# A change to a kernel

A Trainium2 kernel in raw Bass. Each change is traced through the code before it is run; then its result is given, and at the end why.

## The inputs

The reference program's inputs, by name, type and shape:

~~~text
L0_attn_a_x: float32 [16, 512, 256]
L0_attn_a_Wq: float32 [256, 256]
L0_attn_a_bq: float32 [256]
L0_attn_a_Wk: float32 [256, 256]
L0_attn_a_bk: float32 [256]
L0_attn_a_Wv: float32 [256, 256]
L0_attn_a_bv: float32 [256]
L0_attn_a_phase_bias: float32 [256]
L0_attn_b_hormone_vectors: float32 [2, 64]
L0_attn_b_norm_w: float32 [256]
L0_attn_b_in_proj_w: float32 [256, 1024]
L0_attn_b_conv_w: float32 [512, 4]
L0_attn_b_conv_b: float32 [512]
L0_attn_b_x_proj_w: float32 [512, 96]
L0_attn_b_dt_proj_w: float32 [64, 512]
L0_attn_b_dt_proj_b: float32 [512]
L0_attn_b_A_log: float32 [512, 16]
L0_attn_b_D: float32 [512]
L0_attn_b_out_proj_w: float32 [512, 256]
L0_ffn_expert_weights: float32 [2048, 2]
L0_ffn_expert_indices: int32 [2048, 2]
L0_ffn_w1_A: float32 [512, 256]
L0_ffn_w1_B: float32 [512, 1024]
L0_ffn_w2_A: float32 [512, 1024]
L0_ffn_w2_B: float32 [512, 256]
~~~

## The kernel

This version passes the check below. Parts that the changes do not touch are left out, as marked.

~~~python
import concourse.bass as bass
from concourse import mybir
from contextlib import ExitStack
import math
import numpy as np
F32 = mybir.dt.float32
I32 = mybir.dt.int32
F32R = mybir.dt.float32r
ALU = mybir.AluOpType
ACT = mybir.ActivationFunctionType
P = 128
EPS = 1e-5
# ... lines 13 to 15 left out
    def has(self, o):
        return not isinstance(self.base, int) or 0 <= 2 * self.base + self.j + o < self.items
# ... lines 18 to 25 left out
def run_steps(eng, emit, items, ahead, after=0):
# ... lines 27 to 34 left out
def attention(nc, x, wqkT, wvT, bqk, bv, phase, inv_wl, ident, x1):
    NB, S, D = x.shape
    TT, KT = S // P, D // P
# ... lines 38 to 42 left out
    with ExitStack() as ctx:
        def sb(name, shape, dt=F32):
            return ctx.enter_context(nc.sbuf_tensor("a_" + name, shape, dt))
        def sem(name):
            return ctx.enter_context(nc.semaphore("a_" + name))
# ... lines 48 to 80 left out
        ring = [ctx.enter_context(nc.psum_tensor(f"a_ring{r}", [P, 512], F32)) for r in range(2)]
# ... lines 82 to 110 left out
        def rows(t, b):
# ... lines 112 to 156 left out
        def _(dve):
# ... lines 158 to 168 left out
            def emit(st):
# ... lines 170 to 175 left out
                if st.has(1):
# ... lines 177 to 193 left out
                    nc.vector.scalar_tensor_tensor(out=rest[:, :, :], in0=turns[:, :, :], scalar=-C1,
                                                   in1=theta[:, :, :], op0=ALU.mult,
                                                   op1=ALU.add).then_inc(reduced, 1)
                    dve.wait_ge(reduced, 5 * b + 3)
                    nc.vector.scalar_tensor_tensor(out=rest[:, :, :], in0=turns[:, :, :], scalar=-C2,
                                                   in1=rest[:, :, :], op0=ALU.mult,
                                                   op1=ALU.add).then_inc(reduced, 1)
# ... lines 201 to 204 left out
                if st.has(2):
# ... lines 206 to 212 left out
                    for k in range(KT):
                        dve.wait_ge(xT_high, KT * b + k + 1)
                        nc.vector.tensor_tensor(xT_lo[h][:, k, :], ps_t[k][:, :], xT_hi[h][:, k, :].bitcast(F32),
                                                ALU.subtract).then_inc(xT_copied, 1)
                if st.has(3):
# ... lines 218 to 226 left out
                    nc.vector.tensor_scalar(var_eps[h][:, :], mv[h][:, :, 1], EPS, None,
                                            ALU.add).then_inc(var_done, 1)
# ... lines 229 to 358 left out
AXIS = mybir.AxisListType
ROUTE = {}
def expert_ffn(nc, tag, x, weights, indices, experts, w1aT, w1b, w2aT, w2b, ident):
    D = x.shape[2]
    TOK, TOPK = weights.shape
    ER, FF = w1b.shape
    E = experts.shape[1]
    R = ER // E
    TS = 256
    HS = TS // P
    NT, KT, FT = TOK // P, D // P, FF // P
    NC = TOPK * NT
    MT = (TOK * TOPK + E * (TS - 1)) // TS
    NH = MT * HS
    QF = FT // 2
# ... lines 374 to 389 stand in the diff
        def sb(name, shape, dt=F32):
            return ctx.enter_context(nc.sbuf_tensor(tag + name, shape, dt))
        def sem(name):
            held.append(nc.alloc_semaphore(tag + name))
            return held[-1]
        def psum(name, shape):
            return ctx.enter_context(nc.psum_tensor(tag + name, shape, F32))
# ... lines 397 to 403 stand in the diff
        w_2a = sb("w_2a", [P, FT, ER])
        w_2b = sb("w_2b", [P, E, D])
        neg_half = sb("neg_half", [P, HS])
        ps_up = [psum(f"ps_up{q}", [P, QF, TS]) for q in range(2)]
        ps_t = psum("ps_t", [P, KT, TS])
        ps_a = psum("ps_a", [P, 2, TS])
        ps_c = psum("ps_c", [P, 2, TS])
        ps_y = psum("ps_y", [P, HS, D])
        r_loaded = sem("r_loaded")
# ... lines 413 to 416 left out
        x_loaded = sem("x_loaded")
# ... lines 418 to 422 left out
        a_full, a_high, a_ready = sem("a_full"), sem("a_high"), sem("a_ready")
# ... lines 424 to 430 stand in the diff
        def load_weights(sp):
# ... lines 432 to 444 left out
        r_stored = sem("r_stored")
        if first:
            with ExitStack() as one:
                r_step, r_pairs, r_list = (sem(n) for n in ("r_step", "r_pairs", "r_list"))
                def rt(name, shape, dt=F32):
                    return one.enter_context(nc.sbuf_tensor(tag + "r_" + name, shape, dt))
                ex_sb = rt("experts", [P, E])
                g_i = rt("g_i", [P, NT, TOPK], I32)
                g_f = rt("g_f", [P, NT, TOPK])
                hit = rt("hit", [P, TOPK, NT, E])
                ones = rt("ones", [P, P])
                zero_first = rt("zero_first", [P, E, NC])
                run = rt("run", [P, P])
                before_p = rt("before_p", [P, P])
                count = rt("count", [P, E, NC])
                upto = rt("upto", [P, E, NC])
                tiles = rt("tiles", [P, E])
                ends = rt("ends", [P, E])
                base = rt("base", [P, E])
                place_e = rt("place_e", [P, NC, E])
                place = rt("place", [P, NC])
                row_hi = rt("row_hi", [P, NC])
                row_lo = rt("row_lo", [P, NC])
                column = rt("column", [P, 1])
                is_lo = rt("is_lo", [P, NC, P], F32R)
                is_hi = rt("is_hi", [P, NC, NH])
# ... lines 471 to 476 stand in the diff
                @block.sync
                def _(sp):
                    sp.dma_start(g_i[:, :, :], indices.rearrange("(t p) k -> p t k", p=P)).then_inc(r_loaded, 16)
                    sp.dma_start(ex_sb[:, :], experts).then_inc(r_loaded, 16)
                    sp.dma_start(id_sb[:, :], ident).then_inc(r_loaded, 16)
# ... lines 482 to 488 stand in the diff
                    nc.vector.memset(ones[:, :], 1.0).then_inc(r_step, 1)
# ... lines 490 to 492 left out
                    dve.wait_ge(r_loaded, 48)
                    nc.vector.tensor_copy(g_f[:, :, :], g_i[:, :, :]).then_inc(r_step, 1)
                    nc.vector.tensor_tensor_scan(run[:, :], ones[:, :], id_sb[:, :], 0.0, ALU.mult,
                                                 ALU.add).then_inc(r_step, 1)
                    dve.wait_ge(r_step, 5)
                    nc.vector.tensor_tensor(before_p[:, :], run[:, :], id_sb[:, :], ALU.subtract).then_inc(r_step, 1)
                    for k in range(TOPK):
                        nc.vector.tensor_tensor(hit[:, k, :, :], ex_sb[:, :].unsqueeze(1).to_broadcast([P, NT, E]),
                                                g_f[:, :, k:k + 1].to_broadcast([P, NT, E]),
                                                ALU.is_equal).then_inc(r_step, 1)
                    dve.wait_ge(r_step, 8)
                    nc.vector.tensor_tensor_scan(run[:, :], ones[:, :], ones[:, :], -1.0, ALU.mult,
                                                 ALU.add).then_inc(r_step, 1)
                    dve.wait_ge(r_pairs, 2)
                    nc.vector.tensor_copy(count[:, :, :], ps_c[:, 0, 0:NC * E].rearrange("p (c e) -> p e c", e=E))\
                        .then_inc(r_step, 1)
                    dve.wait_ge(r_step, 10)
                    nc.vector.tensor_tensor_scan(upto[:, :, :].rearrange("p e c -> p (e c)"),
                                                 zero_first[:, :, :].rearrange("p e c -> p (e c)"),
                                                 count[:, :, :].rearrange("p e c -> p (e c)"), 0.0, ALU.mult,
                                                 ALU.add).then_inc(r_step, 1)
                    dve.wait_ge(r_step, 11)
                    nc.vector.tensor_scalar(tiles[:, :], upto[:, :, NC - 1], 1.0 / TS, 0.5 - 0.5 / TS,
                                            ALU.mult, ALU.add).then_inc(r_step, 1)
                    dve.wait_ge(r_step, 12)
                    nc.vector.tensor_scalar(tiles[:, :], tiles[:, :], MAGIC, None, ALU.add).then_inc(r_step, 1)
                    dve.wait_ge(r_step, 13)
                    nc.vector.tensor_scalar(tiles[:, :], tiles[:, :], MAGIC, None, ALU.subtract).then_inc(r_step, 1)
                    dve.wait_ge(r_step, 14)
                    nc.vector.tensor_tensor_scan(ends[:, :], ones[:, 0:E], tiles[:, :], 0.0, ALU.mult,
                                                 ALU.add).then_inc(r_step, 1)
# ... lines 524 to 526 left out
                    nc.vector.tensor_tensor(base[:, :], ends[:, :], tiles[:, :], ALU.subtract).then_inc(r_step, 1)
                    nc.vector.tensor_tensor(place_e[:, :, :], upto[:, :, :].rearrange("p e c -> p c e"),
                                            ps_a[:, 0, 0:NC * E].rearrange("p (c e) -> p c e", e=E),
                                            ALU.add).then_inc(r_step, 1)
                    dve.wait_ge(r_step, 17)
                    nc.vector.tensor_scalar(base[:, :], base[:, :], float(TS), None, ALU.mult).then_inc(r_step, 1)
                    dve.wait_ge(r_step, 19)
                    nc.vector.tensor_tensor(place_e[:, :, :], place_e[:, :, :],
                                            base[:, :].unsqueeze(1).to_broadcast([P, NC, E]),
                                            ALU.add).then_inc(r_step, 1)
                    dve.wait_ge(r_step, 20)
                    nc.vector.tensor_tensor(place_e[:, :, :], place_e[:, :, :],
                                            hit[:, :, :, :].rearrange("p k t e -> p (k t) e"),
                                            ALU.mult).then_inc(r_step, 1)
                    dve.wait_ge(r_step, 21)
                    nc.vector.tensor_reduce(place[:, :], place_e[:, :, :], AXIS.X, ALU.add).then_inc(r_step, 1)
                    dve.wait_ge(r_pairs, 3)
                    nc.vector.tensor_copy(column[:, :], ps_t[:, 0, 0:1]).then_inc(r_step, 1)
# ... lines 545 to 551 stand in the diff
                    nc.vector.tensor_scalar(row_hi[:, :], row_hi[:, :], MAGIC, None, ALU.subtract).then_inc(r_step, 1)
                    dve.wait_ge(r_step, 26)
                    nc.vector.scalar_tensor_tensor(out=row_lo[:, :], in0=row_hi[:, :], scalar=-float(P),
                                                   in1=place[:, :], op0=ALU.mult, op1=ALU.add).then_inc(r_step, 1)
                    nc.vector.tensor_tensor(is_hi[:, :, :], run[:, 0:NH].unsqueeze(1).to_broadcast([P, NC, NH]),
                                            row_hi[:, :].unsqueeze(2).to_broadcast([P, NC, NH]),
                                            ALU.is_equal).then_inc(r_step, 1)
                    dve.wait_ge(r_step, 28)
# ... lines 560 to 587 stand in the diff
                    pairs = hit[:, :, :, :].rearrange("p k t e -> p (k t e)")
                    nc.tensor.matmul(ps_a[:, 0, 0:NC * E], before_p[:, :], pairs, start=True,
                                     stop=True).then_inc(r_pairs, 1)
                    nc.tensor.matmul(ps_c[:, 0, 0:NC * E], ones[:, :], pairs, start=True,
# ... lines 592 to 598 stand in the diff
                                               stop=(c == NC - 1))
                    ins.then_inc(r_pairs, 1)
        if not first:
            x_all = sb("x_all", [P, NT, D])
            y_back = sb("y_back", [P, NC, D])
# ... lines 604 to 607 left out
        xg = [sb(f"xg{r}", [P, HS, D]) for r in range(XR)]
        xn = [sb(f"xn{r}", [P, HS, D]) for r in range(2)]
        stats = sb("stats", [P, HS, 6])
        mv = [sb(f"mv{r}", [P, HS, 2]) for r in range(2)]
        var_eps = [sb(f"var_eps{r}", [P, HS]) for r in range(2)]
        rstd = [sb(f"rstd{r}", [P, HS]) for r in range(2)]
        xT = [sb(f"xT{r}", [P, KT, TS]) for r in range(2)]
# ... lines 615 to 643 stand in the diff
            sp.wait_ge(stored, 16 * NT)
        @block.gpsimd
        def _(pool):
            def fetch(j):
                if j >= XR:
                    pool.wait_ge(xn_ready, j - XR + 1)
                for h in range(HS):
                    n = HS * j + h
                    nc.gpsimd.indirect_dma_start(xg[j % XR][:, h, :], None, xf,
                                                 bass.IndirectOffsetOnAxis(slots[:, n:n + 1], 0))\
                        .then_inc(x_got[j % XR], 16)
            def power(j):
                r = j % 2
                pool.wait_ge(eps_added, j + 1)
# ... lines 658 to 675 stand in the diff
            fetch(0)
            fetch(1)
            power(0)
            power(1)
# ... lines 680 to 703 stand in the diff
            def measure(j):
                r = j % 2
                dve.wait_ge(x_got[j % XR], 16 * HS * (j // XR + 1))
                if j >= 2:
                    dve.wait_ge(rstd_done, j - 1)
                for h in range(HS):
                    nc.vector.bn_stats(stats[:, h, :], xg[j % XR][:, h, :])
                dve.drain()
                for h in range(HS):
# ... lines 713 to 715 left out
                nc.vector.tensor_scalar(var_eps[r][:, :], mv[r][:, :, 1], EPS, None, ALU.add).then_inc(eps_added, 1)
# ... lines 717 to 730 left out
            def low(j):
                dve.wait_ge(a_high, j + 1)
                nc.vector.tensor_tensor(a_split[j % 2][:, 1, :], ps_a[:, j % 2, :],
                                        a_split[j % 2][:, 0, :].bitcast(F32), ALU.subtract).then_inc(a_ready, 1)
# ... lines 735 to 739 left out
            def split(j):
# ... lines 741 to 744 left out
                nc.vector.tensor_tensor(s_lo[j % 2][:, :], w_1b[:, bass.ds(e, 1), :, :].rearrange("p a q f -> p (a q f)"),
                                        s_hi[j % 2][:, :].bitcast(F32), ALU.subtract).then_inc(s_split, 1)
            if not first:
                dve.wait_ge(r_loaded, 64)
# ... lines 749 to 756 left out
            for j in range(MT + 1):
                if j + 1 < MT:
# ... lines 759 to 761 left out
                if j + 2 < MT:
                    normalise(j + 2)
                if j + 1 < MT:
                    split(j + 1)
                    low(j + 1)
                if j + 3 < MT:
                    measure(j + 3)
            if first:
# ... lines 770 to 776 stand in the diff
                    nc.vector.scalar_tensor_tensor(out=x_all[:, t, :], in0=y_back[:, k * NT + t, :],
                                                   scalar=g_w[:, t, k:k + 1], in1=x_all[:, t, :], op0=ALU.mult,
                                                   op1=ALU.add).then_inc(added if k else weighed, 1)
        @block.scalar
        def _(act):
            def high(j):
# ... lines 783 to 785 left out
                nc.scalar.activation(a_split[j % 2][:, 0, :], ps_a[:, j % 2, :], ACT.Copy).then_inc(a_high, 1)
            def bend(j, q):
                act.wait_ge(up_done, 2 * j + q + 1)
                if j:
                    act.wait_ge(down_done, 2 * j + q - 1)
# ... lines 791 to 799 stand in the diff
                    act.wait_ge(up_done, 2 * j - 2)
                nc.scalar.activation(s_hi[j % 2][:, :], w_1b[:, bass.ds(e, 1), :, :].rearrange("p a q f -> p (a q f)"),
                                     ACT.Copy).then_inc(s_high, 1)
            if not first:
                act.wait_ge(r_loaded, 64)
# ... lines 805 to 807 left out
            for j in range(MT + 1):
                if j < MT:
                    bend(j, 0)
                if j + 1 < MT:
                    split(j + 1)
                if j < MT:
                    bend(j, 1)
                if j + 1 < MT:
# ... lines 816 to 819 left out
        def _(pe):
            if not first:
                pe.wait_ge(r_loaded, 64)
# ... lines 823 to 868 left out
            def back(j):
                e = pe.value_load(owner[0:1, j:j + 1], min_val=0, max_val=E - 1)
                pe.wait_ge(c_ready, j + 1)
                if j:
                    pe.wait_ge(y_ready, j)
# ... lines 874 to 897 left out
def mamba(nc, x_in, out, w_in, conv_w, conv_b, norm_w, w_x, w_dt, b_dt, a_log, d_skip, w_out,
          pick_bc, sum_n, ident):
    NB, S, D = x_in.shape
    DI = w_out.shape[0]
    K = conv_w.shape[2]
    R = w_dt.shape[0]
    RX = w_x.shape[1]
    N = (RX - R) // 2
    TT, KT, CT = S // P, D // P, DI // P
    CH, Q = 32, P // 32
    G = N // Q
    NP = N // 2
    TOK, TOPK = ROUTE["weights"].shape
    NTK = TOK // P
    TOKB = TOK // S
    YG = 4
# ... lines 914 to 946 left out
    order = [turn for i in sorted(TURNS) for turn in TURNS[i]]
# ... lines 948 to 952 left out
    with ExitStack() as ctx:
        def sb(name, shape, dt=F32):
            return ctx.enter_context(nc.sbuf_tensor("m_" + name, shape, dt))
        def sem(name):
            return ctx.enter_context(nc.semaphore("m_" + name))
# ... lines 958 to 984 left out
        up = sb("up", [P, 2, PAD + S])
# ... lines 986 to 999 left out
        state = sb("state", [P, RING, 2, S])
# ... lines 1001 to 1007 stand in the diff
        ex_x = bdiag[:, :, :, :].rearrange("p n t c -> p (n t c)").rearrange("p (t d) -> p t d", d=D)
        ps_d = [psum(f"ps_d{r}", [P, 2, S]) for r in range(2)]
        ps_y = psum("ps_y", [P, TT, P])
        ps_u = psum("ps_u", [P, S])
        ps_a = ps_y[:, 0, 0:CT * N]
        ps_f = [psum(f"ps_f{r}", [P, S]) for r in range(2)]
        bc_rows = nc.dram_tensor("m_bc_rows", [2, N, S], F32, kind="Internal").ap()
# ... lines 1015 to 1048 left out
        weighed = sem("weighed")
        summed = sem("summed")
# ... lines 1051 to 1057 stand in the diff
        placed, bias_set = sem("placed"), sem("bias_set")
        OVER = {"T": (hT_ready, KT), "U": (up_ready, CT), "V": (u_ready, CT), "Z": (z_ready, CT),
                "X": (xd_ready, 1), "B": (bt_ready, 1), "DT": (dt_part, CT), "DU": (duT_ready, CT),
                "Y": (gated, CT), "O": (o_added, 2)}
        def rows(t, b):
# ... lines 1063 to 1065 left out
        def load_x(sp, st):
            if st.has(1):
                sp.wait_ge(t_full, KT * st.item(2))
            sp.dma_start(xin[:, :, :], rows(x_in, st.item(2))).then_inc(xin_loaded, 16)
# ... lines 1070 to 1076 stand in the diff
            for dst, src in ((nw[:, :], norm_w), (cw[:, :, :], conv_w), (cb[:, :], conv_b),
                             (win[:, :, :], w_in.rearrange("(k p) e -> p k e", p=P))):
                sp.dma_start(dst, src).then_inc(w_loaded, 16)
            for dst, src in ((wx[:, :, :], w_x.rearrange("(k p) e -> p k e", p=P)), (wdt[0:R, :], w_dt)):
                sp.dma_start(dst, src).then_inc(v_loaded, 16)
# ... lines 1082 to 1087 stand in the diff
                return v if isinstance(v, int) else sp.snap(v)
            def c_pair(st, o, n):
# ... lines 1090 to 1097 left out
            def emit(st):
# ... lines 1099 to 1101 left out
                if st.has(-1):
# ... lines 1103 to 1105 left out
                    sp.dma_start(xw[:, :, :], rows(out, b)).then_inc(res_back, 16)
                if st.has(0):
                    c_pair(st, 0, NP - 1)
                if st.has(2) and st.has(1):
                    if ORDER[st.item(2)] < TOKB:
                        sp.wait_ge(ex_stored, 16 * (NTK // YG))
                    load_x(sp, st)
                if st.has(1) and not st.has(0):
                    for g in range(NTK // YG):
                        sp.wait_ge(ex_added, YG * (g + 1))
                        sp.dma_start(x_tok[YG * g * P:YG * (g + 1) * P, :].rearrange("(t p) d -> p t d", p=P),
                                     ex_x[:, YG * g:YG * (g + 1), :]).then_inc(ex_stored, 16)
# ... lines 1118 to 1124 left out
                if st.has(-1):
                    b = st.item(-1)
                    sp.wait_ge(o_added, 2 * b + 2)
                    sp.dma_start(rows(out, b), xw[:, :, :]).then_inc(stored, 16)
                if st.has(2):
                    b = st.item(2)
                    sp.wait_ge(res_made, b + 1)
                    sp.dma_start(rows(out, b), xw[:, :, :]).then_inc(res_stored, 16)
# ... lines 1133 to 1143 left out
                emit(Step(n // 2, n % 2, NB))
            sp.wait_ge(stored, 16 * NB)
# ... lines 1146 to 1158 stand in the diff
                if st.has(1):
                    pool.wait_ge(xh_ready, TT * b)
                nc.gpsimd.tensor_tensor(rrms[:, :], mv[:, :, 1], eps[:, :], ALU.add).then_inc(norm_step, 1)
                nc.gpsimd.tensor_tensor(res_shift[:, :], mv[:, :, 0], minus[:, :], ALU.mult).then_inc(norm_step, 1)
# ... lines 1163 to 1165 left out
                nc.gpsimd.tensor_tensor(rrms[:, :], rstd[:, :], rstd[:, :], ALU.mult).then_inc(norm_step, 1)
                nc.gpsimd.tensor_tensor(res_scale[:, :], rstd[:, :], minus[:, :], ALU.subtract).then_inc(norm_ready, 1)
                nc.gpsimd.tensor_tensor(res_shift[:, :], res_shift[:, :], rstd[:, :], ALU.mult).then_inc(norm_ready, 1)
                pool.wait_ge(norm_step, 7 * b + 4)
                nc.gpsimd.tensor_tensor(rrms[:, :], rrms[:, :], mv[:, :, 1], ALU.mult).then_inc(norm_step, 1)
                pool.wait_ge(norm_step, 7 * b + 5)
                nc.gpsimd.tensor_tensor(rrms[:, :], rrms[:, :], eps[:, :], ALU.add).then_inc(norm_step, 1)
# ... lines 1173 to 1176 left out
                nc.gpsimd.tensor_tensor(h_scale[:, :], rstd[:, :], rrms[:, :], ALU.mult).then_inc(norm_ready, 1)
                nc.gpsimd.tensor_tensor(h_shift[:, :], res_shift[:, :], rrms[:, :], ALU.mult).then_inc(norm_ready, 1)
            def finish_dt(st, o, k):
# ... lines 1180 to 1183 left out
                nc.gpsimd.tensor_tensor(sp_l[:, :], sp_l[:, :], sp_a[:, :], ALU.subtract).then_inc(sp_fix, 1)
                pool.wait_ge(sp_fix, n + 1)
                pool.wait_ge(dt_part, n + 1)
                nc.gpsimd.tensor_tensor(dt_sb[:, k % DR, :], dt_sb[:, k % DR, :], sp_l[:, :], ALU.add).then_inc(dt_ready, 1)
# ... lines 1188 to 1191 left out
                nc.gpsimd.tensor_tensor(du_sb[:, k % 2, :], dt_sb[:, k % DR, :], u_sb[h][:, k, :],
                                        ALU.mult).then_inc(du_ready, 1)
            def diagonal(st, o, n):
# ... lines 1195 to 1198 left out
                nc.gpsimd.tensor_tensor(bdiag[:, n // 2, :, :], id_sb[:, :].unsqueeze(1).to_broadcast([P, 2 * TT, P]),
                                        bt[h][:, 2 * n:2 * n + 2, :].rearrange("p n t -> p (n t)").unsqueeze(2)
                                        .to_broadcast([P, 2 * TT, P]), ALU.mult).then_inc(b_made[n // 2], 1)
            def emit(st):
                for i in range(UN):
                    if st.has(0):
# ... lines 1205 to 1209 left out
                        nc.gpsimd.tensor_tensor(s, s, c_all[:, n, :, :], ALU.mult).then_inc(weighed, 1)
# ... lines 1211 to 1213 left out
                        finish_dt(st, 1, (24, 30).index(i))
                    if i == 26 and st.has(1) and not st.has(0):
# ... lines 1216 to 1229 stand in the diff
            nc.vector.memset(neg_half[:, :], -0.5).then_inc(consts_set, 1)
            nc.vector.memset(minus[:, :], -1.0).then_inc(consts_set, 1)
# ... lines 1232 to 1246 left out
            for c in range(CT):
                for k in range(K):
# ... lines 1249 to 1255 stand in the diff
                nc.vector.scalar_tensor_tensor(out=ex_x[:, t, :], in0=ex_y[1][:, t, :], scalar=tok_w[:, t, 1:2],
                                               in1=ex_x[:, t, :], op0=ALU.mult, op1=ALU.add).then_inc(ex_added, 1)
            def dt_relu(st, o, k):
# ... lines 1259 to 1263 left out
                nc.vector.scalar_tensor_tensor(out=dt_sb[:, k % DR, :], in0=f_bank("DT", k)[:, :], scalar=0.0,
                                               in1=sp_e[:, :], op0=ALU.max, op1=ALU.add).then_inc(dt_part, 1)
            def y_read(st, o, c):
# ... lines 1267 to 1270 left out
                nc.vector.tensor_copy(y_sb[:, :, :], ps_y[:, :, :]).then_inc(y_out, 1)
            def gate(st, o, c):
# ... lines 1273 to 1276 left out
                nc.vector.scalar_tensor_tensor(out=f[:, :], in0=u_sb[h][:, c, :], scalar=dsk[:, c:c + 1],
                                               in1=f[:, :], op0=ALU.mult, op1=ALU.add).then_inc(skipped, 1)
                dve.wait_ge(skipped, n + 1)
                dve.wait_ge(z_ready, n + 1)
                nc.vector.tensor_tensor(z_sb[h][:, c, :], f[:, :], z_sb[h][:, c, :], ALU.mult).then_inc(gated, 1)
            def scale(st, o, i):
# ... lines 1283 to 1290 left out
                nc.vector.tensor_tensor(ps_d[0][:, :, :], ps_u[:, :].unsqueeze(1).to_broadcast([P, 2, S]),
                                        b_all[:, n // 2, :, :], ALU.mult).then_inc(scaled, 1)
            def emit(st):
                for i in range(UN):
                    if st.has(0):
# ... lines 1296 to 1301 left out
                        nc.vector.tensor_tensor_scan(state[:, r, :, :].rearrange("p n t -> p (n t)"),
                                                     decay[:, r, :, :].rearrange("p n t -> p (n t)"),
                                                     ps_d[i % 2][:, :, :].rearrange("p n t -> p (n t)"), 0.0,
                                                     ALU.mult, ALU.add).then_inc(scanned, 1)
# ... lines 1306 to 1315 left out
                    if i in (18, 24) and st.has(-1):
# ... lines 1317 to 1319 left out
                        nc.vector.tensor_tensor(xw[:, 2 * v:2 * v + 2, :], xw[:, 2 * v:2 * v + 2, :],
                                                f_bank("O", v)[:, :].rearrange("p (t d) -> p t d", d=D),
                                                ALU.add).then_inc(o_added, 1)
# ... lines 1323 to 1329 left out
                    if i == 11 and st.has(1) and not st.has(0):
                        dve.wait_ge(ex_loaded, 32)
# ... lines 1332 to 1340 left out
        def _(act):
# ... lines 1342 to 1345 left out
            nc.scalar.activation(aneg[:, :, :], aneg[:, :, :], ACT.Copy, scale=-1.0).then_inc(a_neg, 1)
# ... lines 1347 to 1349 left out
            nc.scalar.activation(wdt[RX:RX + 1, :], ps_u[RX:RX + 1, :], ACT.Copy).then_inc(bias_set, 1)
# ... lines 1351 to 1379 left out
            def to_duT(st, o, c):
# ... lines 1381 to 1384 left out
                nc.scalar.activation(duT[:, c % DR, :, :].rearrange("p t d -> p (t d)"), f_bank("DU", c)[:, :],
                                     ACT.Copy).then_inc(duT_ready, 1)
            def put_du(st, o, c):
# ... lines 1388 to 1391 left out
                nc.scalar.activation(ps_u[:, :], du_sb[:, c % 2, :], ACT.Copy).then_inc(du_put, 1)
# ... lines 1393 to 1414 left out
            def emit(st):
                for i in range(UN):
                    if i == 30 and st.has(1) and not st.has(0):
                        act.wait_ge(cleared, 1)
                        act.wait_ge(ex_stored, 16 * (NTK // YG))
# ... lines 1420 to 1630 left out
def kernel(**inputs):
# ... lines 1632 to 1634 left out
    NB, S, D = x.shape
# ... lines 1636 to 1641 left out
    R, CH, E = m["dt_proj_w"].shape[0], 32, 8
    Q = P // CH
    G = N // Q
    part = np.arange(P)
# ... lines 1646 to 1693 left out
~~~

## The check

Each version is built for the chip and then run in the instruction-level simulator with its race detector on. The run must end, and the outputs must be finite and agree with the reference within bounds. A version can fail by a data race, a semaphore race, a deadlock, NaN or inf, wrong values, a read of memory that it has not written, or a refusal by the build. The simulator fills memory that was never written with NaN and refuses most reads of bytes that still belong to an earlier tile.

## Change 1, to the kernel above

~~~diff
--- before.py
+++ after.py
@@ -374,16 +374,17 @@
     HF = FF // 2
     MAGIC = 1.5 * 2.0 ** 23
     XR = 4
+    YR = 3
     YG = 4
     xf = x.rearrange("b s d -> (b s) d")
     first = "slots" not in ROUTE
     if first:
         ROUTE["slots"] = nc.dram_tensor("r_slots", [P, NH], I32, kind="Internal").ap()
-        ROUTE["places"] = nc.dram_tensor("r_places", [P, NC], I32, kind="Internal").ap()
+        ROUTE["rows"] = nc.dram_tensor("r_rows", [P, NH], I32, kind="Internal").ap()
         ROUTE["owner"] = nc.dram_tensor("r_owner", [1, MT], I32, kind="Internal").ap()
         ROUTE["weights"] = weights
     held = []
-    y_rows = nc.dram_tensor(tag + "y_rows", [MT * TS, D], F32, kind="Internal").ap()
+    y_rows = nc.dram_tensor(tag + "y_rows", [P + TOK * TOPK, D], F32, kind="Internal").ap()
     if first:
         ROUTE["y_rows"] = y_rows
     with ExitStack() as ctx:
@@ -397,7 +398,7 @@
         id_sb = sb("ident", [P, P])
         g_w = sb("g_w", [P, NT, TOPK])
         slots = sb("slots", [P, NH], I32)
-        places = sb("places", [P, NC], I32)
+        pair_row = sb("pair_row", [P, NH], I32)
         owner = sb("owner", [1, MT], I32)
         w_1a = sb("w_1a", [P, KT, E, 2, R])
         w_1b = sb("w_1b", [P, E, 2, HF // 2])
@@ -424,7 +425,7 @@
         up_done, gelu_done, down_done = sem("up_done"), sem("gelu_done"), sem("down_done")
         c_ready = sem("c_ready")
         y_full, y_ready = sem("y_full"), sem("y_ready")
-        y_stored = [sem(f"y_stored{r}") for r in range(2)]
+        y_stored = sem("y_stored")
         y_got = [sem(f"y_got{g}") for g in range(NT // YG)]
         weighed, added = sem("weighed"), sem("added")
         stored = sem("stored")
@@ -471,6 +472,8 @@
                 tok_hi = rt("tok_hi", [P, NC, 2, NH], F32R)
                 list_lo = rt("list_lo", [P, NH])
                 list_f = rt("list_f", [P, NH])
+                token_f = rt("token_f", [P, NH])
+                later = rt("later", [P, NH])
                 passed = rt("passed", [P, MT, E])
                 owner_f = rt("owner_f", [P, MT])
                 block = one.enter_context(nc.Block())
@@ -482,7 +485,7 @@
                     load_weights(sp)
                     sp.wait_ge(r_list, 3)
                     sp.dma_start(ROUTE["slots"], slots[:, :]).then_inc(r_stored, 16)
-                    sp.dma_start(ROUTE["places"], places[:, :]).then_inc(r_stored, 16)
+                    sp.dma_start(ROUTE["rows"], pair_row[:, :]).then_inc(r_stored, 16)
                     sp.dma_start(ROUTE["owner"], owner[:, :]).then_inc(r_stored, 16)
                 @block.vector
                 def _(dve):
@@ -545,7 +548,6 @@
                     dve.wait_ge(r_step, 22)
                     nc.vector.tensor_scalar(row_hi[:, :], place[:, :], 1.0 / P, 0.5 / P - 0.5,
                                             ALU.mult, ALU.add).then_inc(r_step, 1)
-                    nc.vector.tensor_copy(places[:, :], place[:, :]).then_inc(r_list, 1)
                     dve.wait_ge(r_step, 24)
                     nc.vector.tensor_scalar(row_hi[:, :], row_hi[:, :], MAGIC, None, ALU.add).then_inc(r_step, 1)
                     dve.wait_ge(r_step, 25)
@@ -560,28 +562,35 @@
                     nc.vector.tensor_tensor(is_lo[:, :, :], run[:, :].unsqueeze(1).to_broadcast([P, NC, P]),
                                             row_lo[:, :].unsqueeze(2).to_broadcast([P, NC, P]),
                                             ALU.is_equal).then_inc(r_step, 1)
-                    for k in range(TOPK):
-                        part = is_hi[:, k * NT:(k + 1) * NT, :]
-                        nc.vector.tensor_tensor(tok_hi[:, k * NT:(k + 1) * NT, 0, :], part,
-                                                run[:, 0:NT].unsqueeze(2).to_broadcast([P, NT, NH]),
-                                                ALU.mult).then_inc(r_step, 1)
+                    nc.vector.tensor_tensor(tok_hi[:, :, 0, :], is_hi[:, :, :],
+                                            run[:, 1:NC + 1].unsqueeze(2).to_broadcast([P, NC, NH]),
+                                            ALU.mult).then_inc(r_step, 1)
                     nc.vector.tensor_scalar(tok_hi[:, :, 1, :], is_hi[:, :, :], column[:, 0:1], None,
                                             ALU.mult).then_inc(r_step, 1)
                     nc.vector.tensor_tensor(passed[:, :, :], ends[:, :].unsqueeze(1).to_broadcast([P, MT, E]),
                                             run[:, 0:MT].unsqueeze(2).to_broadcast([P, MT, E]),
                                             ALU.is_le).then_inc(r_step, 1)
+                    dve.wait_ge(r_step, 32)
+                    nc.vector.tensor_reduce(owner_f[:, :], passed[:, :, :], AXIS.X, ALU.add).then_inc(r_step, 1)
                     dve.wait_ge(r_step, 33)
-                    nc.vector.tensor_reduce(owner_f[:, :], passed[:, :, :], AXIS.X, ALU.add).then_inc(r_step, 1)
-                    dve.wait_ge(r_step, 34)
                     nc.vector.tensor_scalar(owner[:, :], owner_f[0:1, :], float(E - 1), None,
                                             ALU.min).then_inc(r_list, 1)
                     dve.wait_ge(r_pairs, 4)
                     nc.vector.tensor_copy(list_lo[:, :], ps_y[:, 0, NH:2 * NH]).then_inc(r_step, 1)
-                    dve.wait_ge(r_step, 35)
+                    dve.wait_ge(r_step, 34)
                     nc.vector.scalar_tensor_tensor(out=list_f[:, :], in0=ps_y[:, 0, 0:NH], scalar=float(P),
                                                    in1=list_lo[:, :], op0=ALU.mult, op1=ALU.add).then_inc(r_step, 1)
-                    dve.wait_ge(r_step, 36)
-                    nc.vector.tensor_copy(slots[:, :], list_f[:, :]).then_inc(r_list, 1)
+                    dve.wait_ge(r_step, 35)
+                    nc.vector.tensor_scalar(token_f[:, :], list_f[:, :], float(P), 0.0, ALU.subtract,
+                                            ALU.max).then_inc(r_step, 1)
+                    nc.vector.tensor_scalar(later[:, :], list_f[:, :], float(P + TOK), float(TOK), ALU.is_ge,
+                                            ALU.mult).then_inc(r_step, 1)
+                    dve.wait_ge(r_step, 37)
+                    nc.vector.tensor_tensor(slots[:, :], token_f[:, :], later[:, :], ALU.subtract).then_inc(r_list, 1)
+                    nc.vector.tensor_scalar(list_lo[:, :], list_f[:, :], 0.0, column[:, 0:1], ALU.is_equal,
+                                            ALU.mult).then_inc(r_step, 1)
+                    dve.wait_ge(r_step, 38)
+                    nc.vector.tensor_tensor(pair_row[:, :], list_f[:, :], list_lo[:, :], ALU.add).then_inc(r_list, 1)
                 @block.tensor
                 def _(pe):
                     pe.wait_ge(r_step, 8)
@@ -592,7 +601,7 @@
                                      stop=True).then_inc(r_pairs, 1)
                     nc.tensor.matmul(ps_t[:, 0, 0:1], before_p[:, :], ones[:, 0:1], start=True,
                                      stop=True).then_inc(r_pairs, 1)
-                    pe.wait_ge(r_step, 32)
+                    pe.wait_ge(r_step, 31)
                     for c in range(NC):
                         ins = nc.tensor.matmul(ps_y[:, 0, 0:2 * NH], is_lo[:, c, :],
                                                tok_hi[:, c, :, :].rearrange("p a h -> p (a h)"), start=(c == 0),
@@ -615,29 +624,29 @@
         a_split = [sb(f"a_split{r}", [P, 2, TS], F32R) for r in range(2)]
         hid = [sb(f"hid{q}", [P, QF, TS]) for q in range(2)]
         c_sb = [sb(f"c_sb{r}", [P, TS]) for r in range(2)]
-        y_sb = [sb(f"y_sb{r}", [P, HS, D]) for r in range(2)]
+        y_sb = [sb(f"y_sb{r}", [P, HS, D]) for r in range(YR)]
         block = ctx.enter_context(nc.Block())
         @block.sync
         def _(sp):
             if not first:
                 sp.dma_start(slots[:, :], ROUTE["slots"]).then_inc(r_loaded, 16)
-                sp.dma_start(places[:, :], ROUTE["places"]).then_inc(r_loaded, 16)
+                sp.dma_start(pair_row[:, :], ROUTE["rows"]).then_inc(r_loaded, 16)
                 sp.dma_start(owner[:, :], ROUTE["owner"]).then_inc(r_loaded, 16)
                 sp.dma_start(id_sb[:, :], ident).then_inc(r_loaded, 16)
             if not first:
                 load_weights(sp)
-            for j in range(MT):
-                if j == MT // 2 and not first:
-                    sp.dma_start(g_w[:, :, :], weights.rearrange("(t p) k -> p t k", p=P)).then_inc(x_loaded, 16)
-                    sp.dma_start(x_all[:, :, :], xf[0:TOK, :].rearrange("(t p) d -> p t d", p=P)).then_inc(x_loaded, 16)
-                sp.wait_ge(y_ready, j + 1)
-                sp.dma_start(y_rows[j * TS:(j + 1) * TS, :].rearrange("(h p) d -> p h d", p=P),
-                             y_sb[j % 2][:, :, :]).then_inc(y_stored[j % 2], 16)
             if first:
                 sp.wait_ge(r_stored, 48)
-                for r in range(2):
-                    sp.wait_ge(y_stored[r], 16 * ((MT - r + 1) // 2))
                 return
+            sp.wait_ge(y_ready, MT // 2)
+            sp.dma_start(g_w[:, :, :], weights.rearrange("(t p) k -> p t k", p=P)).then_inc(x_loaded, 16)
+            sp.dma_start(x_all[:, :, :], xf[0:TOK, :].rearrange("(t p) d -> p t d", p=P)).then_inc(x_loaded, 16)
+            sp.wait_ge(y_stored, 16 * NH)
+            for g in range(NT // YG):
+                for k in range(TOPK):
+                    sp.dma_start(y_back[:, k * NT + g * YG:k * NT + (g + 1) * YG, :],
+                                 y_rows[P + k * TOK + g * YG * P:P + k * TOK + (g + 1) * YG * P, :]
+                                 .rearrange("(t p) d -> p t d", p=P)).then_inc(y_got[g], 16)
             for t in range(NT):
                 sp.wait_ge(added, t + 1)
                 sp.dma_start(xf[t * P:(t + 1) * P, :], x_all[:, t, :]).then_inc(stored, 16)
@@ -658,18 +667,28 @@
                 if j >= 2:
                     pool.wait_ge(xn_ready, j - 1)
                 nc.gpsimd.tensor_tensor(rstd[r][:, :], var_eps[r][:, :], neg_half[:, :], ALU.pow).then_inc(rstd_done, 1)
-            def stage(j):
+            def ranks_in(j):
                 e = pool.value_load(owner[0:1, j:j + 1], min_val=0, max_val=E - 1)
                 if j >= 2:
                     pool.wait_ge(a_full, j - 1)
                 nc.gpsimd.tensor_copy(s_1a[j % 2][:, :, :],
                                       w_1a[:, :, bass.ds(e, 1), :, :].rearrange("p k a h r -> p k (a h r)"))\
                     .then_inc(s_ranked, 1)
+            def downs_in(j):
+                e = pool.value_load(owner[0:1, j:j + 1], min_val=0, max_val=E - 1)
                 if j >= 2:
                     pool.wait_ge(down_done, 2 * j - 2)
                 if j == 0:
                     pool.wait_ge(down_loaded, 48)
                 nc.gpsimd.tensor_copy(s_2a[j % 2][:, :, :], w_2a[:, :, bass.ds(e * R, R)]).then_inc(s_downed, 1)
+            def scatter(j, h):
+                n = HS * j + h
+                if h == 0:
+                    pool.wait_ge(y_ready, j + 1)
+                if n:
+                    pool.wait_ge(y_stored, 16 * n)
+                nc.gpsimd.indirect_dma_start(y_rows, bass.IndirectOffsetOnAxis(pair_row[:, n:n + 1], 0),
+                                             y_sb[j % YR][:, h, :], None).then_inc(y_stored, 16)
             pool.wait_ge(consts_set, 1)
             if not first:
                 pool.wait_ge(r_loaded, 64)
@@ -680,24 +699,25 @@
             for j in range(2, XR):
                 fetch(j)
             pool.wait_ge(w_loaded, 16 * 2 * KT)
-            stage(0)
+            ranks_in(0)
+            downs_in(0)
             for j in range(MT):
                 if j + 2 < MT:
                     power(j + 2)
+                if j + 1 < MT:
+                    ranks_in(j + 1)
+                if j >= 2:
+                    scatter(j - 2, 1)
                 if j + XR < MT:
                     fetch(j + XR)
                 if j + 1 < MT:
-                    stage(j + 1)
-            if first:
-                return
-            for r in range(2):
-                pool.wait_ge(y_stored[r], 16 * ((MT - r + 1) // 2))
-            for t in range(NT):
-                for k in range(TOPK):
-                    c = k * NT + t
-                    nc.gpsimd.indirect_dma_start(y_back[:, c, :], None, y_rows,
-                                                 bass.IndirectOffsetOnAxis(places[:, c:c + 1], 0))\
-                        .then_inc(y_got[t // YG], 16)
+                    downs_in(j + 1)
+                if j:
+                    scatter(j - 1, 0)
+            scatter(MT - 2, 1)
+            for h in range(HS):
+                scatter(MT - 1, h)
+            pool.wait_ge(y_stored, 16 * NH)
         @block.vector
         def _(dve):
             nc.vector.memset(neg_half[:, :], -0.5).then_inc(consts_set, 1)
@@ -770,7 +790,7 @@
                 return
             dve.wait_ge(x_loaded, 32)
             for t in range(NT):
-                dve.wait_ge(y_got[t // YG], 16 * TOPK * YG)
+                dve.wait_ge(y_got[t // YG], 16 * TOPK)
                 for k in range(TOPK):
                     if k:
                         dve.wait_ge(weighed, t + 1)
@@ -791,9 +811,9 @@
                 nc.scalar.activation(hid[q][:, :, :], ps_up[q][:, :, :], ACT.Gelu).then_inc(gelu_done, 1)
             def y_out(j):
                 act.wait_ge(y_full, j + 1)
-                if j >= 2:
-                    act.wait_ge(y_stored[j % 2], 16 * (j // 2))
-                nc.scalar.activation(y_sb[j % 2][:, :, :], ps_y[:, :, :], ACT.Copy).then_inc(y_ready, 1)
+                if j >= YR:
+                    act.wait_ge(y_stored, 16 * HS * (j - YR + 1))
+                nc.scalar.activation(y_sb[j % YR][:, :, :], ps_y[:, :, :], ACT.Copy).then_inc(y_ready, 1)
             def split(j):
                 e = act.value_load(owner[0:1, j:j + 1], min_val=0, max_val=E - 1)
                 if j >= 2:
@@ -1001,7 +1021,6 @@
         y_sb = sb("y", [P, TT, P])
         a_nat = sb("a_nat", [P, Q * CT, G])
         b_nat = sb("b_nat", [P, CT])
-        places = sb("places", [P, TOPK * NTK], I32)
         tok_w = sb("tok_w", [P, NTK, TOPK])
         ex_y = [t[:, :, :, :].rearrange("p r n s -> p (r n s)").rearrange("p (t d) -> p t d", d=D)
                 for t in (decay, state)]
@@ -1051,7 +1070,7 @@
         y_out = sem("y_out")
         res_back = sem("res_back")
         stored = sem("stored")
-        ex_listed, ex_loaded = sem("ex_listed"), sem("ex_loaded")
+        ex_loaded = sem("ex_loaded")
         ex_got = [sem(f"ex_got{g}") for g in range(NTK // YG)]
         ex_weighed, ex_added, ex_stored = sem("ex_weighed"), sem("ex_added"), sem("ex_stored")
         cleared = sem("cleared")
@@ -1070,7 +1089,6 @@
         block = ctx.enter_context(nc.Block())
         @block.sync
         def _(sp):
-            sp.dma_start(places[:, :], ROUTE["places"]).then_inc(ex_listed, 16)
             load_x(sp, Step(-1, 0, NB))
             for dst, src in ((id_sb[:, :], ident), (a_nat[:, :, :], a_log), (b_nat[:, :], b_dt)):
                 sp.dma_start(dst, src).then_inc(a_loaded, 16)
@@ -1082,6 +1100,11 @@
             for dst, src in ((tok_w[:, :, :], ROUTE["weights"].rearrange("(t p) k -> p t k", p=P)),
                              (ex_x, x_tok[0:TOK, :].rearrange("(t p) d -> p t d", p=P))):
                 sp.dma_start(dst, src).then_inc(ex_loaded, 16)
+            for g in range(NTK // YG):
+                for k in range(TOPK):
+                    sp.dma_start(ex_y[k][:, YG * g:YG * (g + 1), :],
+                                 ROUTE["y_rows"][P + k * TOK + YG * g * P:P + k * TOK + YG * (g + 1) * P, :]
+                                 .rearrange("(t p) d -> p t d", p=P)).then_inc(ex_got[g], 16)
             for dst, src in ((wout[:, :, :], w_out.rearrange("(k p) e -> p k e", p=P)), (dsk[:, :], d_skip)):
                 sp.dma_start(dst, src).then_inc(o_loaded, 16)
             def count(v):
@@ -1146,13 +1169,6 @@
         @block.gpsimd
         def _(pool):
             pool.wait_ge(consts_set, 3)
-            pool.wait_ge(ex_listed, 16)
-            def fetch(t):
-                for k in range(TOPK):
-                    c = k * NTK + t
-                    nc.gpsimd.indirect_dma_start(ex_y[k][:, t, :], None, ROUTE["y_rows"],
-                                                 bass.IndirectOffsetOnAxis(places[:, c:c + 1], 0))\
-                        .then_inc(ex_got[t // YG], 16)
             def norm(st):
                 b = st.item(2)
                 pool.wait_ge(mv_done, b + 1)
@@ -1216,14 +1232,8 @@
                         pool.wait_ge(ex_stored, 16 * (NTK // YG))
                     if i in (26, 28) and st.has(1):
                         diagonal(st, 1, i - 25)
-                    if i == 13 and st.has(2) and not st.has(1):
-                        for t in range(YG // 2):
-                            fetch(t)
                     if i == 13 and st.has(2):
                         norm(st)
-                    if i == 13 and st.has(2) and not st.has(1):
-                        for t in range(YG // 2, NTK):
-                            fetch(t)
             run_steps(pool, emit, NB, 2, 1)
         @block.vector
         def _(dve):
@@ -1249,7 +1259,7 @@
                     nc.vector.tensor_scalar(tap[:, c, k, :], id_sb[:, :], cw[:, c, k:k + 1], None,
                                             ALU.mult).then_inc(set_up, 1)
             def add_experts(t):
-                dve.wait_ge(ex_got[t // YG], 16 * TOPK * YG)
+                dve.wait_ge(ex_got[t // YG], 16 * TOPK)
                 nc.vector.scalar_tensor_tensor(out=ex_x[:, t, :], in0=ex_y[0][:, t, :], scalar=tok_w[:, t, 0:1],
                                                in1=ex_x[:, t, :], op0=ALU.mult, op1=ALU.add).then_inc(ex_weighed, 1)
                 dve.wait_ge(ex_weighed, t + 1)
~~~

### Trace

1. Hunks in order.
- Head: `YR = 3`; `ROUTE["places"]` becomes `ROUTE["rows"]` [P, NH]; `y_rows` becomes `[P + TOK * TOPK, D]`.
- `places` becomes `pair_row` [P, NH] I32; `y_stored` becomes one semaphore.
- Routing: adds `token_f`, `later`; drops the `places` copy; merges two `tok_hi` writes; renumbers `r_step`; builds `slots` and `pair_row`; PE waits 31.
- Buffers and SP: `y_sb` has YR slots; SP no longer stores y; it loads `y_back` with plain DMAs.
- Pool: `stage` is split into `ranks_in` and `downs_in`; `scatter` is added; gathers go.
- DVE waits `16 * TOPK`; ACT `y_out` uses YR.
- `mamba`: `places`, `ex_listed` and the Pool `fetch` go; SP loads `ex_y` at setup; `ex_got` waits `16 * TOPK`.

2. `r_step` numbering. Working from `dve.wait_ge(r_step, 28)`, which covers `is_hi`: `is_lo` is 29, the single `tok_hi` write 30, the column half 31, `passed` 32. PE `wait_ge(r_step, 31)` covers is_lo and both halves of tok_hi. `wait_ge(r_step, 32)` covers `passed`, `owner_f` is 33 and is waited for. `list_lo` is 34, `list_f` 35, `token_f` 36, `later` 37, second `list_lo` 38. Every wait (34, 35, 37, 38) sits directly before its reader. The Trainium skill's VectorE page says the drain does not make a same-engine read-after-write safe; these waits supply the order. Rewriting `list_lo` cannot disturb `list_f`, which finished at 35. `hit` supplies two increments (7 and 8), so TOPK is 2.

3. `r_list`. Formerly places, owner, slots; now owner, slots, pair_row. SP still waits 3, the full count, before storing all three. `r_stored` still gets three DMAs, waited for as 48.

4. Does the list decode properly? The second `run` scan starts at -1 and adds ones, so run[i] = i, and `run[:, 1:NC + 1]` is c+1. `column` is `before_p` summed over earlier partitions, which is p. Hence `list_f` = P(c+1) + p, and with c = k·NT + t it is P + k·TOK + token. For k=0, token 5: 133; `token_f` = 5, `later` = 0, slot 5. For k=1, token 5: 133+TOK; token_f = TOK+5, later = TOK, slot 5. An empty slot gives 0: token_f = max(-128, 0) = 0, later = 0, slot 0, a valid token. The F32R products involve 0/1 and small integers. Both matmul outputs, `0:NH` and `NH:2*NH`, keep their places.

5. `pair_row`. An empty slot has (list_f == 0)·column = p, so row p in 0..127; a used slot keeps list_f. Are destination indices unique within one scatter, as the Trainium skill's DMA page demands? Pairs occupy distinct slots, and unused lanes take distinct p below P. They are. The greatest row is P + TOK·TOPK − 1, inside the tensor. The operand mix (immediate 0.0 and a [P,1] fp32 pointer) is two ordinary scalar operands, and all operands are SBUF. I32 output from fp32 replaces an I32 output of a copy on the same engine; values are whole.

6. Scatter order. `scatter` calls by iteration: j=1 (0,0); j=2 (0,1),(1,0); j=3 (1,1),(2,0); last j=MT−1 (MT−3,1),(MT−2,0); then (MT−2,1),(MT−1,0),(MT−1,1). So n runs 0, 1, 2 … NH−1 without a gap. Each with n>0 waits `16 * n`, so only one scatter is in flight. Can partial counts of two DMAs meet one wait? Not with that chain. Repeated writes of trash rows 0..127 are ordered by the same waits.

7. `y_sb` reuse. `y_out(3)` writes slot 0 and waits 16·2·1 = 32, which means scatters n=0 and 1 of tile 0 are finished. At j=MT−1 the wait is 32(MT−3), ending tile MT−4, the earlier owner of that slot. `scatter(j,0)` waits `y_ready` j+1; `scatter(j,1)` follows it on Pool, so its source is written too.

8. Can Pool's new wait deadlock? At iteration j it waits for tile j−1 output only after issuing `power(j+2)`, `ranks_in(j+1)`, `fetch(j+XR)` and `downs_in(j+1)`. ACT's visible loop at j needs `bend(j)` and `split(j+1)`; DVE needs `normalise(j+2)`, `low(j+1)` and `measure(j+3)`. All their Pool inputs precede `scatter(j-1, 0)`; fetch(j+3) was issued an iteration before. The exact position of `y_out` is in lines left out, but the MT+1 loop count suits tile j−1. In reverse, `y_out(j)` waits for scatter(j−3,1), issued in iteration j−1 behind scatter(j−3,0) of iteration j−2, which wants y_ready(j−2) and the scatters before it. The scatters' own waits behind `y_out(j)` go to tiles before j. `downs_in(j+1)` waits down_done 2j, tile j−1, as `stage` did; the a_full wait is likewise unchanged. No cycle appears.

9. SP in the second call waits `y_ready` MT//2, loads `g_w` and `x_all`, then waits `y_stored` 16·NH. Every pair row P… has been written by then, so `y_back` reads no unwritten DRAM. A group gets one DMA per k, total 32, equal to `16 * TOPK`. Stores to `xf` follow `added`, hence come after the gathers that fed those results. In the first call SP returns early, but Pool falls through to `pool.wait_ge(y_stored, 16 * NH)`, so the scatters finish inside the block. The preceding form had SP wait and Pool read in `mamba`, so the block boundary already carried a cross-engine order; the new form carries it from Pool to SP.

10. `pair_row` producer. In the first call DVE writes it in the routing block, as it does `slots`. In the second SP loads it among four DMAs, and Pool waits `r_loaded` 64 before scattering. `indirect_dma_start` takes out, out_offset, in, in_offset: y_rows, index, y_sb, None, correct for a scatter.

11. `mamba`. `ex_y` now fills `decay` and `state` at setup. Could an earlier user of those buffers collide? The removed gathers for t=0,1 were held by `consts_set` and `ex_listed`, while the rest followed `norm`. Setup users in left-out lines cannot be inspected; printed ones touch aneg, wdt, tap. Later ACT waits `ex_stored`, after `ex_added`, after `ex_got`. Slices with k and g cover all NTK entries; the token order t·P+p agrees with `ex_x`. Both DMAs of a group reach 32.

12. Space. `y_sb` grows by HS·D·4 bytes and two tiny [P, NH] buffers are added, while others go; the total cannot be formed.

13. Weighing. No certain fault was found. The riskiest new access is the single-semaphore `scatter` chain on the three y slots; `pool.wait_ge(y_stored, 16 * n)` together with ACT's `16 * HS * (j - YR + 1)` closes it. Remaining risk is the earlier `ex_y` load against unseen setup lines, and space. The forecast is a pass.

Verdict before the run: it passes the check (chance of passing: 85 in 100).

### Result

The version passed the check. It also gave the right result on a Trainium2 chip.

## Why change 1 passed

A near version failed with a data race:

~~~text
RaceCondition: Single-core race (core 0)
WRITE(f1_y_rows) without proper synchronization with prior op WRITE(f1_y_rows) that updates f1_y_stored2 to 16, but this WRITE only waited on f1_y_stored2 >= 0. Both are SDMA packets (numbered per (queue, engine) ring, over the whole run, in the order their producers registered them): prior is packet #22 on SWDGE queue 0 (qPoolDynamic) engine 5; current is packet #23 on SWDGE queue 0 (qPoolDynamic) engine 5: same ring (engine 5), but no packet from #22 up to (not including) #23 carries DMB or WB, and a bit on the later packet itself orders nothing before it. Remedy: DMB or WB on the earlier pa [cut]
[cut]
~~~

From that version to this one (the hunks that bear on the fault; 3 others are left out):

~~~diff
--- before.py
+++ after.py
@@ -426,5 +426,5 @@
         c_ready = sem("c_ready")
         y_full, y_ready = sem("y_full"), sem("y_ready")
-        y_stored = [sem(f"y_stored{r}") for r in range(YR)]
+        y_stored = sem("y_stored")
         y_got = [sem(f"y_got{g}") for g in range(NT // YG)]
         weighed, added = sem("weighed"), sem("added")
@@ -681,10 +682,12 @@
                     pool.wait_ge(down_loaded, 48)
                 nc.gpsimd.tensor_copy(s_2a[j % 2][:, :, :], w_2a[:, :, bass.ds(e * R, R)]).then_inc(s_downed, 1)
-            def scatter(j):
-                pool.wait_ge(y_ready, j + 1)
-                for h in range(HS):
-                    n = HS * j + h
-                    nc.gpsimd.indirect_dma_start(y_rows, bass.IndirectOffsetOnAxis(pair_row[:, n:n + 1], 0),
-                                                 y_sb[j % YR][:, h, :], None).then_inc(y_stored[j % YR], 16)
+            def scatter(j, h):
+                n = HS * j + h
+                if h == 0:
+                    pool.wait_ge(y_ready, j + 1)
+                if n:
+                    pool.wait_ge(y_stored, 16 * n)
+                nc.gpsimd.indirect_dma_start(y_rows, bass.IndirectOffsetOnAxis(pair_row[:, n:n + 1], 0),
+                                             y_sb[j % YR][:, h, :], None).then_inc(y_stored, 16)
             pool.wait_ge(consts_set, 1)
             if not first:
@@ -697,18 +700,23 @@
                 fetch(j)
             pool.wait_ge(w_loaded, 16 * 2 * KT)
-            stage(0)
+            ranks_in(0)
+            downs_in(0)
             for j in range(MT):
                 if j + 2 < MT:
                     power(j + 2)
+                if j + 1 < MT:
+                    ranks_in(j + 1)
+                if j >= 2:
+                    scatter(j - 2, 1)
                 if j + XR < MT:
                     fetch(j + XR)
                 if j + 1 < MT:
-                    stage(j + 1)
-                if j >= 2:
-                    scatter(j - 2)
-            scatter(MT - 2)
-            scatter(MT - 1)
-            for r in range(YR):
-                pool.wait_ge(y_stored[r], 16 * HS * ((MT - r + YR - 1) // YR))
+                    downs_in(j + 1)
+                if j:
+                    scatter(j - 1, 0)
+            scatter(MT - 2, 1)
+            for h in range(HS):
+                scatter(MT - 1, h)
+            pool.wait_ge(y_stored, 16 * NH)
         @block.vector
         def _(dve):
@@ -805,5 +813,5 @@
                 act.wait_ge(y_full, j + 1)
                 if j >= YR:
-                    act.wait_ge(y_stored[j % YR], 16 * HS * (j // YR))
+                    act.wait_ge(y_stored, 16 * HS * (j - YR + 1))
                 nc.scalar.activation(y_sb[j % YR][:, :, :], ps_y[:, :, :], ACT.Copy).then_inc(y_ready, 1)
             def split(j):
~~~

The riskiest access is the padding write in `y_rows`. A used slot of `pair_row` names its own row from P upward, but an empty slot in lane p names row p. Two scatters that both have an empty slot in lane p therefore write the same row. `if n:` with `pool.wait_ge(y_stored, 16 * n)` makes each scatter wait for the full count of all earlier ones, and calls run n = 0 to NH − 1 without a gap.

The near version issued both halves of a tile under one `y_ready` wait, with no wait on `y_stored[j % YR]` between them. The message shows a write to `f1_y_rows` raising `f1_y_stored2` to 16 and a second one that waited only for 0, as packets #22 and #23 of one ring on engine 5. The pair is likely h = 0 and h = 1 of tile 2. The Trainium skill's DMA page agrees: two DMAs through one engine are not ordered, only the completion semaphore orders them. That rule decides the case.

The other new order also holds: ACT's `16 * HS * (j - YR + 1)` is 32 at j = 3, exactly both scatters of tile 0, so `y_sb` slot 0 is free. No printed reader touches rows below P, and no run of the near version on a chip is shown.

The trace in hindsight. The forecast was right. Step 6 decided it: it noted that repeated writes of rows 0 to 127 are ordered by the `16 * n` waits, the very waits the near version lacked. Step 5 supplied the duplicate rows. Step 8 rested partly on the left-out place of `y_out`, step 11 on unseen setup uses of `decay` and `state`, and step 12 on a space total that could not be formed; the pass settles these for the build and the simulator.

To carry over. When a gather is turned into a scatter with padding rows, check that different scatters cannot name the same row, or that each waits for the full completion count of the earlier ones; one queue or engine does not order them.
